# A change to a kernel

A Trainium2 kernel in raw Bass. Each change is traced through the code before it is run; then its result is given, and at the end why.

## The inputs

From the reference program:

~~~python
kernel_name = 'mk_prb_d1_jaxref_r8_114a4e'
~~~

The reference program's inputs, by name, type and shape:

~~~text
L0_attn_x: float32 [4, 512, 256]
L0_attn_wq: float32 [256, 2048]
L0_attn_w_down: float32 [256, 128]
L0_attn_w_up: float32 [128, 4096]
L0_attn_wo: float32 [2048, 256]
L0_ffn_gate_w: float32 [8, 256]
L0_ffn_w1: float32 [8, 256, 176]
L0_ffn_w2: float32 [8, 176, 256]
L0_ffn_w3: float32 [8, 256, 176]
L0_ffn_sw1: float32 [256, 176]
L0_ffn_sw2: float32 [176, 256]
L0_ffn_sw3: float32 [256, 176]
~~~

## The kernel

This version passes the check below. Parts that the changes do not touch are left out, as marked.

~~~python
from contextlib import ExitStack
import concourse.bass as bass
import numpy as np
from concourse import mybir
B, T, D = 4, 512, 256
H, DH, DL = 16, 128, 128
E, HID, TOP_K = 8, 176, 2
ROUTED_SCALE = 2.5
ROPE_BASE = 10000.0
EPS = 1e-5
SCALE = DH ** -0.5
P = 128
KD = D // P
NT = T // P
TT = B * NT
PAIRS = H // 2
HIDDEN = (E + 1) * HID
HTILES = -(-HIDDEN // P)
FPAIRS = -(-HTILES // 2)
# ... lines 20 to 25 stand in the diff
PER_GROUP = 2 * TOP_K
RTILES = (TOP_K * B * T + E * (P - 1)) // P
STILES = TT
FTILES = STILES + RTILES
F_AT = -3
GAPS = (STILES - 3, STILES - 2)
F_LAST = F_AT + FTILES - 1 + len(GAPS)
UP = 2 * HID
W13, W2C = KD * UP, 2 * D
FCOLS = W13 + W2C
PART = [slice(0, W13), slice(W13, FCOLS)]
# ... lines 37 to 43 left out
AX = mybir.AxisListType
WQ, WK, WUV, WO = 0, 512, 768, 1024
# ... lines 46 to 54 left out
def moe_attention_kernel(nc, x_d, attn_d, ffn_d, wdown_d, gate_d, cos_d, sin_d, mask_d, ident_d,
                         iota_d, sel_d, out_d):
    with ExitStack() as ctx:
        def sb(name, shape, dt=F32):
            return ctx.enter_context(nc.sbuf_tensor(name, shape, dt))
        def ps(name, shape):
            return ctx.enter_context(nc.psum_tensor(name, shape, F32))
        def sem(name):
            return ctx.enter_context(nc.semaphore(name))
        xs_d = nc.dram_tensor("xs_sorted", (RTILES * P, DX), F32).ap()
        ys_d = nc.dram_tensor("ys_tokens", (1 + TOP_K * TT * P, D), F32).ap()
        ws_d = nc.dram_tensor("expert_parts", (E, P, 2 * FCOLS), F32).ap()
        acc = sb("acc", [P, TT, D])
        xn_hi = sb("xn_hi", [P, KD, B * T], F32R)
        xn_lo = sb("xn_lo", [P, KD, B * T], F32R)
        ct_hi = sb("ct_hi", [P, B * T], F32R)
        ct_lo = sb("ct_lo", [P, B * T], F32R)
        c_hi = sb("c_hi", [P, TT, DL], F32R)
        c_lo = sb("c_lo", [P, TT, DL], F32R)
# ... lines 74 to 79 left out
        raw_f = sb("raw_f", [P, FCOLS])
        split = sb("split", [P, W13], F32R)
# ... lines 82 to 88 left out
        m_hi = sb("m_hi", [P, 2, 2 * D], F32R)
        m_lo = sb("m_lo", [P, 2, 2 * D], F32R)
# ... lines 91 to 99 left out
        nbias = sb("nbias", [P, 2, NT])
        sums = sb("sums", [P, 4, NT])
        rsum = sb("rsum", [P, 4, NT])
# ... lines 103 to 107 left out
        bn = sb("bn", [P, NT, 6])
        mv = sb("mv", [P, TT, 2])
# ... lines 110 to 116 stand in the diff
        steps_t = sb("steps_t", [P, 5, E])
        pick = sb("pick", [P, TOP_K, TT, E])
        best = sb("best", [P, TOP_K, TT])
        best_e = sb("best_e", [P, TT])
        topw = sb("topw", [P, TOP_K, TT])
        tsum = sb("tsum", [P, 2, TT])
        chosen = sb("chosen", [P, TT * E], BF16)
        before = sb("before", [P, P], BF16)
        ones = sb("ones", [P, P], BF16)
        tiles_of = sb("tiles_of", [P, 3, 2 * E])
        place = sb("place", [P, TOP_K, TT], I32)
        owner = sb("owner", [P, 40], I32)
# ... lines 129 to 132 left out
        u_bank = ps("u_acc", [P, T])
        qk_bank = ps("qk_proj", [P, T])
        f_bank = ps("ffn", [P, T])
        out_bank = [ps(f"out_acc{i}", [P, 2, D]) for i in range(2)]
        ld_x, ld_const = [sem(f"ld_x{b}") for b in range(B)], sem("ld_const")
        ld_table, ld_a = sem("ld_table"), sem("ld_a")
        ld_raw, st_part = sem("ld_raw"), [sem(f"st_part{n}") for n in range(3)]
        ld_xs, st_y = [sem(f"ld_xs{i}") for i in range(2)], [sem(f"st_y{i}") for i in range(2)]
        ld_w13, ld_w2 = sem("ld_w13"), sem("ld_w2")
        st_zero, st_rows, ld_rows = sem("st_zero"), sem("st_rows"), [sem(f"ld_rows{g}") for g in range(GROUPS)]
        st_out = sem("st_out")
        stats, var_ok, std_ok = sem("stats"), sem("var_ok"), sem("std_ok")
        inv_step = sem("inv_step")
# ... lines 146 to 153 stand in the diff
        ids_ok, ids2_ok, home_ok = sem("ids_ok"), sem("ids2_ok"), sem("home_ok")
        wa_hi_ok, wa_lo_ok = sem("wa_hi_ok"), sem("wa_lo_ok")
        m_ok, m_hi_ok, m_lo_ok = sem("m_ok"), sem("m_hi_ok"), sem("m_lo_ok")
        part_hi_ok, part_lo_ok = sem("part_hi_ok"), sem("part_lo_ok")
        sh_hi_ok, sh_lo_ok = sem("sh_hi_ok"), sem("sh_lo_ok")
        proj_ok, swap_ok = sem("proj_ok"), sem("swap_ok")
        cosm_ok, sinm_ok, rot_ok, rhi_ok, rlo_ok = ([sem(f"{n}_{x}") for x in "qk"] for n in (
            "cosm_ok", "sinm_ok", "rot_ok", "rhi_ok", "rlo_ok"))
        score_ok, max_ok, exp_ok, rsum_ok = sem("score_ok"), sem("max_ok"), sem("exp_ok"), sem("rsum_ok")
        pt_ok, pthi_ok, ptlo_ok = sem("pt_ok"), sem("pthi_ok"), sem("ptlo_ok")
        w_ok, uhi_ok, ulo_ok = sem("w_ok"), sem("uhi_ok"), sem("ulo_ok")
        d_ok, add_ok = sem("d_ok"), sem("add_ok")
        fx_ok, xshi_ok, xslo_ok = sem("fx_ok"), sem("xshi_ok"), sem("xslo_ok")
        hu_ok, th_ok, gated_ok, g_ok = sem("hu_ok"), sem("th_ok"), sem("gated_ok"), sem("g_ok")
# ... lines 168 to 183 stand in the diff
        back = [raw_f[:, n * D:n * D + D] for n in range(4)] + [raw_a[:, n * D:n * D + D] for n in range(6)] + [
            wt[:, n // 4, n % 4 * D:n % 4 * D + D].bitcast(F32) for n in range(6)]
        def f32(ap):
            return ap.bitcast(F32)
# ... lines 188 to 190 left out
        def flat(ap):
            return ap.rearrange("p t e -> p (t e)")
# ... lines 193 to 199 left out
        def ffn_tile(s):
            return s - F_AT - sum(g < s for g in GAPS) if F_AT <= s <= F_LAST and s not in GAPS else None
        def routed(f):
# ... lines 203 to 209 stand in the diff
            RAW_DMAS.append(RAW_DMAS[-1] + sum(len(cuts(e * HID + n, m, P)) for n, m in ((0, P), (P, HID - P))))
# ... lines 211 to 216 stand in the diff
            return range(n, n + SCATTERS.get(s, 0))
        BACK = {F_LAST + 3: (0, 1), F_LAST + 4: (2, 3), F_LAST + 5: (4, 5), F_LAST + 6: (6, 7)}
# ... lines 219 to 224 stand in the diff
            return f_bank if late(m) and j % 2 else pt_bank
        def back_steps(s):
# ... lines 227 to 229 left out
        def _(sp):
            def expert_up(e):
                up = raw_f[:, 0:W13].rearrange("p (k w n) -> p k w n", k=KD, w=2)
                for a, z in cuts(e * HID, HID, 2 * P):
                    for w, base in enumerate((W1, W3)):
# ... lines 235 to 238 left out
            def expert_down(e):
                for c in range(2):
                    first, rows = e * HID + c * P, min(P, HID - c * P)
                    for a, z in cuts(first, rows, P):
                        src = ffn_d[a // (2 * P)][a % P:a % P + z - a, W2 + a // P % 2 * D:W2 + a // P % 2 * D + D]
                        sp.dma_start(raw_f[a - first:z - first, W13 + c * D:W13 + c * D + D], src).then_inc(ld_raw, 16)
# ... lines 245 to 268 left out
            def expert_step(n):
                if n > 0:
                    to = ws_d[(n - 1) // 2].rearrange("p (a c) -> p a c", a=2)
# ... lines 272 to 283 left out
            def rows_in(t):
                if t >= RTILES:
                    return
                if t == 0:
                    sp.wait_ge(st_rows, 16 * TOP_K * TT)
# ... lines 289 to 293 left out
            def weights_in(t, part):
                if t >= RTILES:
                    return
# ... lines 297 to 303 stand in the diff
                    owner_reg[0] = sp.value_load(owner[0:1, t:t + 1], min_val=0, max_val=E - 1)
                    sp.wait_ge(hu_ok, f)
# ... lines 306 to 355 left out
        def _(pe):
            def product(out, pairs, start, stop, **kw):
                n = 0
                for (a_hi, a_lo), (b_hi, b_lo) in pairs:
                    for a, b in ((a_hi, b_hi), (a_hi, b_lo), (a_lo, b_hi)):
                        last = pe.matmul(out, a, b, start=start and n == 0,
                                         stop=stop and n == 3 * len(pairs) - 1, **kw)
                        n += 1
                return last
            def value_output(bank):
                for hp in range(2):
                    last = pe.matmul(bank[:, hp * D:hp * D + D], raw_a[:, WUV + hp * DL:WUV + hp * DL + DL],
                                     raw_a[:, WO + hp * D:WO + hp * D + D], start=True, stop=True)
                last.then_inc(m_ok, 1)
            def x_rows(b, k, bank):
                for i in range(NT):
                    pe.wait_ge(xn_ok, NT * b + i + 1)
                    last = pe.transpose(bank[:, i * P:i * P + P], xn[:, NT * b + i, k * P:k * P + P], ident[:, :])
                last.then_inc(xt_ok, 1)
            def x_of(b):
# ... lines 376 to 397 stand in the diff
                pe.matmul(rank_bank[:, 0:TT * E], before[:, :], chosen[:, :], start=True, stop=True)
                pe.matmul(rank_bank[:, TT * E:2 * TT * E], ones[:, :], chosen[:, :], start=True,
                          stop=True).then_inc(rank_ok, 1)
            pe.wait_ge(ld_const, 16 * N_CONST)
            for k in range(KD):
# ... lines 403 to 405 left out
            def project(m, which):
# ... lines 407 to 412 left out
                if m % 2 == 0 and m < 8:
                    pe.wait_ge(*((xlo_ok, KD * (b + 1)), (ctlo_ok, b + 1))[which])
                if which == 0:
                    if m == 0:
                        pe.wait_ge(xlo_ok, KD)
# ... lines 418 to 443 left out
            def transposes(m, j):
# ... lines 445 to 456 left out
                for i in range(j, NT):
                    a = PR_AT[i] + j * P
                    last = pe.transpose(turn_bank(m, j)[:, (i - j) * P:(i - j + 1) * P], probs[:, m % 2, a:a + P],
                                        ident[:, :])
                last.then_inc(pt_ok, 1)
            def weighted(m, j):
# ... lines 463 to 466 left out
                if m == 0:
                    pe.wait_ge(clo_ok, B)
# ... lines 469 to 471 left out
                last = product(u_bank[:, j * P:T], [((c_hi[:, t, :], c_lo[:, t, :]),
                                                     (pt_hi[:, a:a + n], pt_lo[:, a:a + n]))], j == 0, j == NT - 1)
                last.then_inc(w_ok, 1)
            def head_output(m, h):
# ... lines 476 to 478 left out
                if h == 0:
                    pe.wait_ge(ulo_ok, m + 1)
                    pe.wait_ge(m_lo_ok, m // 8 + 1)
                    if m % 8 == 3 and m // 8 + 1 < PAIRS:
# ... lines 483 to 489 stand in the diff
                c = slice(hp * D, hp * D + D)
                for n in range(2):
                    t = slice((2 * h + n) * P, (2 * h + n + 1) * P)
                    last = product(out_bank[h][:, n, :], [((u_hi[:, t], u_lo[:, t]), (m_hi[:, par, c], m_lo[:, par, c]))],
                                   n == 0, n == 1, skip_group_check=True)
                last.then_inc(d_ok, 1)
# ... lines 496 to 500 left out
            def sorted_rows(f):
# ... lines 502 to 506 left out
                for k in range(KD):
                    last = pe.transpose(f_bank[:, k * P:k * P + P], xs[:, t % 2, k * P:k * P + P], ident[:, :])
                last.then_inc(fx_ok, 1)
            def hidden(f):
# ... lines 511 to 525 left out
                product(f_bank[:, 0:UP], list(zip(x, w)), True, True).then_inc(hu_ok, 1)
            def hidden_rows(f):
# ... lines 528 to 530 left out
                for c in range(2):
                    last = pe.transpose(f_bank[:, c * P:c * P + P], g[:, c * P:c * P + P], ident[:, :])
                last.then_inc(gt_ok, 1)
            def expert_output(f):
# ... lines 535 to 542 left out
                product(f_bank[:, 0:D], list(zip(x, w)), True, True).then_inc(y_ok, 1)
            def batch_rows(s):
                b = pro_batch(s)
# ... lines 546 to 551 stand in the diff
                b = pro_batch(s)
                if b is None:
                    return
                if b == 0:
# ... lines 556 to 563 stand in the diff
                scores(s + 1, 0)
                weighted(s, 0)
# ... lines 566 to 577 left out
                if r == 3:
                    pe.wait_ge(ld_a, 16 * (q + 1))
                    pe.wait_ge(add_ok, NT * (s - 1) + 2)
# ... lines 581 to 595 left out
        def _(ac):
            def m_parts(p_count, parity, bank):
                ac.wait_ge(m_ok, p_count)
                ac.activation(m_hi[:, parity, :], bank, ACT.Copy).then_inc(m_hi_ok, 1)
            def x_high(b, k, bank):
                ac.wait_ge(xt_ok, KD * b + k + 1)
                ac.activation(xn_hi[:, k, b * T:b * T + T], bank[:, :], ACT.Copy).then_inc(xhi_ok, 1)
# ... lines 603 to 618 stand in the diff
            ac.activation(wa_hi[:, 0, :], raw_a[:, 0:WUV], ACT.Copy).then_inc(wa_hi_ok, 1)
            m_parts(1, 0, f_bank[:, :])
            std_of(1, slice(NT, TT))
            def batch_latents(b):
# ... lines 623 to 635 stand in the diff
                    last = ac.activation(wt[:, 0, c], raw_f[:, c], ACT.Copy)
                last.then_inc(sh_hi_ok, 1)
            def expert_parts(n):
                ac.wait_ge(ld_raw, 16 * RAW_DMAS[n + 1])
                need(ac, st_part[0], 16 * n)
                c = PART[n % 2]
                ac.activation(split[:, 0:c.stop - c.start], raw_f[:, c], ACT.Copy).then_inc(part_hi_ok, 1)
            def swap(m, which):
# ... lines 644 to 647 left out
                for half in range(2):
                    last = ac.activation(swapped[64 * half:64 * half + 64, which, :],
                                         qk_bank[64 - 64 * half:128 - 64 * half, :], ACT.Copy)
                last.then_inc(swap_ok, 1)
# ... lines 652 to 702 left out
            def result(f):
# ... lines 704 to 708 left out
                ac.activation(ysb[:, t % 2, :], f_bank[:, 0:D], ACT.Copy).then_inc(yev_ok, 1)
            def weights(s):
                q, r = prep(s)
                if r == 2:
                    need(ac, proj_ok, 16 * (q - 1))
                    ac.wait_ge(ld_a, 16 * (q + 1))
                    ac.activation(wa_hi[:, q % 2, :], raw_a[:, 0:WUV], ACT.Copy).then_inc(wa_hi_ok, 1)
                if r == 3:
                    need(ac, d_ok, 16 * (q - 1))
                    m_parts(q + 1, q % 2, out_bank[0][:, :, :].rearrange("p n d -> p (n d)"))
            for s in range(-LEAD, SLOTS):
                f, b, b1 = ffn_tile(s), pro_batch(s), pro_batch(s - 1)
                result(ffn_tile(s - 1))
                pt_parts(s, 2)
                exps(s + 1, 1)
# ... lines 724 to 731 stand in the diff
                rot_parts(s + 3, 0)
                pt_parts(s + 1, 0)
                if s > -LEAD:
# ... lines 735 to 741 left out
                for n in part_steps(s):
                    expert_parts(n)
                swap(s + 4, 0)
# ... lines 745 to 752 stand in the diff
        @block.gpsimd
        def _(pool):
            pool.memset(raw_f[:, W13 + D:FCOLS], 0.0).then_inc(zero_ok, 1)
            pool.memset(g[:, :], 0.0).then_inc(zero_ok, 1)
            pool.memset(u_lo[:, 0:DX].bitcast(U32), 0).then_inc(zero_ok, 1)
            pool.memset(scan[:, :, 0:TT + 1, :], 0.0).then_inc(const_ok, 1)
            pool.memset(tiles_of[:, :, 0:E], 0.0).then_inc(const_ok, 1)
            pool.memset(ones[:, :], 1.0).then_inc(const_ok, 1)
            pool.wait_ge(ld_const, 16 * N_CONST)
            pool.tensor_scalar(iota_e[:, :], iota[:, :], 1.0, -float(E), ALU.mult, ALU.add).then_inc(const_ok, 1)
            for n in range(2):
                pool.tensor_scalar(steps_r[:, n, :], iota[:, :], float(P), float(n * E * P), ALU.mult,
                                   ALU.add).then_inc(const_ok, 1)
            for n in range(5):
                pool.tensor_scalar(steps_t[:, n, :], iota[:, :], 1.0, float(n * E), ALU.mult,
                                   ALU.add).then_inc(const_ok, 1)
# ... lines 769 to 774 left out
            def shared_parts():
                pool.wait_ge(sh_hi_ok, 1)
                for c in PART:
                    last = pool.tensor_tensor(wt[:, 1, c], raw_f[:, c], f32(wt[:, 0, c]), ALU.subtract)
# ... lines 779 to 787 left out
            def rotate(m, which):
                if not exists(m):
                    return
                pool.wait_ge(cosm_ok[which], m + 1)
                pool.wait_ge(sinm_ok[which], m + 1)
                pool.tensor_tensor(rot[:, which, :], rot[:, which, :], swapped[:, which, :],
                                   ALU.add).then_inc(rot_ok[which], 1)
# ... lines 795 to 800 left out
            def scatter(n):
                k, t = divmod(n, TT)
                if n == 0:
                    pool.wait_ge(place_ok, 1)
                    pool.wait_ge(st_zero, 16 * 3)
                    pool.wait_ge(ids_ok, 1)
                if n == TT:
                    pool.wait_ge(st_rows, 16 * TT)
                    pool.tensor_scalar(xn[:, :, D:DX], xn[:, :, D:DX], 1.0, float(TT * P), ALU.mult,
                                       ALU.add).then_inc(ids2_ok, 1)
                    pool.wait_ge(ids2_ok, 1)
                pool.indirect_dma_start(out=xs_d, out_offset=bass.IndirectOffsetOnAxis(ap=place[:, k, t:t + 1], axis=0),
                                        in_=xn[:, t, :], in_offset=None).then_inc(st_rows, 16)
# ... lines 814 to 823 left out
            def row_homes(f):
                t = routed(f)
                if t is None:
                    return
# ... lines 828 to 845 stand in the diff
                if s == -LEAD + 1:
                    pool.tensor_scalar(before[:, :], mask[:, T - P:T], -1.0, None, ALU.is_lt).then_inc(const_ok, 1)
        @block.vector
        def _(ve):
            steps = {"route": 0, "inv": 0, "adds": 0, "shared": 0, "back": 0}
            def step(ins):
                steps["route"] += 1
                ins.then_inc(route_step, 1)
                ve.wait_ge(route_step, steps["route"])
            def variance(b):
                ve.wait_ge(ld_x[b], 16)
                need(ve, inv_step, b)
                for i in range(NT):
                    last = ve.bn_stats(bn[:, i, :], acc[:, NT * b + i, :])
                last.then_inc(stats, 1)
                ve.wait_ge(stats, b + 1)
                for i in range(NT):
                    last = ve.bn_aggr(mv[:, NT * b + i, :], bn[:, i, :])
                last.then_inc(inv_step, 1)
            def guarded(n, t, b):
                ve.wait_ge(inv_step, b)
                ve.tensor_scalar(rstd[:, 0, t], mv[:, t, 1], EPS, None, ALU.add).then_inc(var_ok, 1)
# ... lines 868 to 875 left out
            def normalised(b):
                for t in range(NT * b, NT * b + NT):
                    ve.tensor_scalar(xn[:, t, 0:D], acc[:, t, :], mv[:, t, 0:1],
                                     rstd[:, 0, t:t + 1], ALU.subtract, ALU.mult).then_inc(xn_ok, 1)
            def x_low(b, k, bank):
                ve.wait_ge(xhi_ok, KD * b + k + 1)
                ve.tensor_tensor(xn_lo[:, k, b * T:b * T + T], bank[:, :],
                                 f32(xn_hi[:, k, b * T:b * T + T]), ALU.subtract).then_inc(xlo_ok, 1)
            def latent_low(b, bank):
# ... lines 885 to 894 stand in the diff
                                 ALU.subtract).then_inc(m_lo_ok, 1)
            variance(0)
            guarded(0, slice(0, NT), 1)
# ... lines 898 to 905 stand in the diff
                x_low(0, k, s_bank[k])
            variance(2)
            variance(3)
            guarded(1, slice(NT, TT), B)
            m_parts(1, 0, f_bank[:, :])
            inverse_std(1, slice(NT, TT))
            normalised(1)
            def batch_latents(b):
# ... lines 914 to 920 stand in the diff
                ve.wait_ge(const_ok, 3 + 1 + 2 + 5)
                step(ve.tensor_scalar(below, mask[:, T - P:T], -1.0, None, ALU.is_ge))
# ... lines 923 to 935 stand in the diff
                of = (score, work)[k]
                step(ve.tensor_reduce(best[:, k, :], of[:, :, :], AX.X, ALU.max))
                step(ve.tensor_tensor(pick[:, k, :, :], of[:, :, :],
                                      best[:, k, :].unsqueeze(2).to_broadcast(all_t), ALU.is_equal))
                step(ve.tensor_tensor(pick[:, k, :, :], pick[:, k, :, :], numbers, ALU.mult))
            def route_pick(k):
                step(ve.tensor_reduce(best_e[:, :], pick[:, k, :, :], AX.X, ALU.min))
                step(ve.tensor_tensor(pick[:, k, :, :], numbers, best_e[:, :].unsqueeze(2).to_broadcast(all_t),
# ... lines 944 to 947 left out
                else:
                    ve.tensor_tensor(chosen[:, :].rearrange("p (t e) -> p t e", e=E), pick[:, 0, :, :],
                                     pick[:, 1, :, :], ALU.add).then_inc(chosen_ok, 1)
            def route_weights():
                step(ve.tensor_tensor(tsum[:, 0, :], best[:, 0, :], best[:, 1, :], ALU.add))
                step(ve.tensor_scalar(tsum[:, 0, :], tsum[:, 0, :], 1e-20, None, ALU.add))
                step(ve.reciprocal(tsum[:, 1, :], tsum[:, 0, :]))
                for k in range(TOP_K):
                    last = ve.scalar_tensor_tensor(out=topw[:, k, :], in0=best[:, k, :], scalar=0.5 * ROUTED_SCALE,
                                                   in1=tsum[:, 1, :], op0=ALU.mult, op1=ALU.mult)
                step(last)
# ... lines 959 to 1001 stand in the diff
                ve.wait_ge(swap_ok, 2 * m + which + 1)
                need(ve, rlo_ok[which], m)
                ve.tensor_tensor(rot[:, which, :], qk_bank[:, :], cos_t[:, :], ALU.mult).then_inc(cosm_ok[which], 1)
            def rotate(m, which):
                if not exists(m):
                    return
                ve.wait_ge(cosm_ok[which], m + 1)
                ve.wait_ge(sinm_ok[which], m + 1)
                ve.tensor_tensor(rot[:, which, :], rot[:, which, :], swapped[:, which, :],
                                 ALU.add).then_inc(rot_ok[which], 1)
            def row_max(m, i):
                if not exists(m):
                    return
                ve.wait_ge(score_ok, 4 * m + NT - i)
# ... lines 1016 to 1053 left out
            def expert_parts(n):
                ve.wait_ge(part_hi_ok, n + 1)
                c = PART[n % 2]
                ve.tensor_tensor(raw_f[:, c].bitcast(F32R), raw_f[:, c], f32(split[:, 0:c.stop - c.start]),
                                 ALU.subtract).then_inc(part_lo_ok, 1)
# ... lines 1059 to 1091 left out
            def add_routed(g):
                ve.wait_ge(ld_rows[g], 16 * PER_GROUP)
                need(ve, add_ok, steps["adds"])
                for k in range(TOP_K):
                    for i in range(2):
                        t = 2 * g + i
                        of = xn[:, t, 0:D] if k == 0 else back[t]
                        if k == 1:
                            ve.wait_ge(yadd_ok, steps["back"] + i + 1)
                        ve.scalar_tensor_tensor(out=acc[:, t, :], in0=of, scalar=topw[:, k, t:t + 1], in1=acc[:, t, :],
                                                op0=ALU.mult, op1=ALU.add).then_inc(yadd_ok, 1)
                steps["back"] += PER_GROUP
# ... lines 1104 to 1106 left out
            for s in range(-LEAD, SLOTS + 1):
                f, b, b1 = ffn_tile(s), pro_batch(s), pro_batch(s - 1)
                q, r = prep(s)
                row_max(s + 1, 0)
                pt_parts(s, 2)
# ... lines 1112 to 1118 stand in the diff
                    route_scores()
                    route_best(0)
                    route_pick(0)
                if s == PICK_AT + 1:
# ... lines 1123 to 1135 stand in the diff
                rotate(s + 3, 0)
                cos_product(s + 3, 1)
# ... lines 1138 to 1143 stand in the diff
                u_parts(s)
                add_group(s, MIDDLE)
                if r == 3:
                    m_parts(q + 1, q % 2, out_bank[0][:, :, :].rearrange("p n d -> p (n d)"))
                if s == PICK_AT + 1:
# ... lines 1149 to 1152 left out
                pt_parts(s + 1, 1)
                add_head(s, 0)
# ... lines 1155 to 1164 stand in the diff
                    if b + 1 < B:
                        normalised(b + 1)
                add_group(s, END)
def _pairs_of_heads(wq, w_up, wo):
    halves = np.concatenate([np.arange(0, DH, 2), np.arange(1, DH, 2)])
    blob = np.zeros((PAIRS, P, ATTN_COLS), wq.dtype)
    q = wq.reshape(KD, P, PAIRS, 2, DH)[..., halves]
    blob[:, :, WQ:WK] = q.transpose(2, 1, 0, 3, 4).reshape(PAIRS, P, -1)
    kv = w_up.reshape(DL, PAIRS, 2, 2, DH)
# ... lines 1174 to 1189 left out
def _constants():
# ... lines 1191 to 1197 left out
    owner = np.arange(FPAIRS * 2 * P) // HID
# ... lines 1199 to 1204 left out
def kernel(**inputs):
# ... lines 1206 to 1208 left out
    ins = {
# ... lines 1210 to 1225 left out
~~~

## The check

Each version is built for the chip and then run in the instruction-level simulator with its race detector on. The run must end, and the outputs must be finite and agree with the reference within bounds. A version can fail by a data race, a semaphore race, a deadlock, NaN or inf, wrong values, a read of memory that it has not written, or a refusal by the build. The simulator fills memory that was never written with NaN and refuses most reads of bytes that still belong to an earlier tile.

## Change 1, to the kernel above

~~~diff
--- before.py
+++ after.py
@@ -20,6 +20,7 @@
 SLOTS = H * B
 LEAD = 4
 CPARTS = 3
+GX = DL + E
 BIG = 1e30
 DX = D + 1
 GROUPS = TT // 2
@@ -110,7 +111,6 @@
         std = sb("std", [P, TT])
         rstd = sb("rstd", [P, 3, TT])
         gate_r = sb("gate_r", [P, KD, E])
-        gate = sb("gate", [P, KD, 2 * E], F32R)
         iota = sb("iota", [P, E])
         iota_e = sb("iota_e", [P, E])
         steps_r = sb("steps_r", [P, 2, E])
@@ -146,8 +146,9 @@
         xn_ok, xt_ok, xhi_ok, xlo_ok = sem("xn_ok"), sem("xt_ok"), sem("xhi_ok"), sem("xlo_ok")
         wd_hi_ok, wd_lo_ok = sem("wd_hi_ok"), sem("wd_lo_ok")
         ct_ok, cthi_ok, ctlo_ok = sem("ct_ok"), sem("cthi_ok"), sem("ctlo_ok")
-        c_ok, chi_ok, clo_ok = sem("c_ok"), sem("chi_ok"), sem("clo_ok")
-        logit_ok, lcopy_ok, lsum_ok, tanh_ok = sem("logit_ok"), sem("lcopy_ok"), sem("lsum_ok"), sem("tanh_ok")
+        c_ok, clo_ok = sem("c_ok"), sem("clo_ok")
+        tanh_ok = sem("tanh_ok")
+        pool_step, counts_ok, tiles_ok, owner_ok = sem("pool_step"), sem("counts_ok"), sem("tiles_ok"), sem("owner_ok")
         route_step, chosen_ok, rank_ok, rcopy_ok, place_ok = (sem("route_step"), sem("chosen_ok"), sem("rank_ok"),
                                                               sem("rcopy_ok"), sem("place_ok"))
         const_ok, zero_ok = sem("const_ok"), sem("zero_ok")
@@ -168,16 +169,16 @@
         gt_ok, ghi_ok, glo_ok = sem("gt_ok"), sem("ghi_ok"), sem("glo_ok")
         y_ok, yev_ok, ysh_ok, yadd_ok = sem("y_ok"), sem("yev_ok"), sem("ysh_ok"), sem("yadd_ok")
         N_CONST, N_TABLE = 4, 3
-        wd_hi = m_hi[:, 1, 0:D].rearrange("p (k n) -> p k n", k=KD)
-        wd_lo = m_lo[:, 1, 0:D].rearrange("p (k n) -> p k n", k=KD)
+        wd_hi = m_hi[:, 1, 0:KD * GX].rearrange("p (k n) -> p k n", k=KD)
+        wd_lo = m_lo[:, 1, 0:KD * GX].rearrange("p (k n) -> p k n", k=KD)
         wd_r = probs[:, 1, 0:D].rearrange("p (k n) -> p k n", k=KD)
         scan = xs[:, :, :].rearrange("p a d -> p (a d)")[:, 0:2 * 2 * TT * E].rearrange("p (a t e) -> p a t e", a=2, e=E)
         route_m = ysb[:, :, :].rearrange("p a d -> p (a d)")
-        logit = route_m[:, 0:2 * TT * E].rearrange("p (t e) -> p t e", t=TT)
         score, work = (route_m[:, n * TT * E:(n + 1) * TT * E].rearrange("p (t e) -> p t e", t=TT) for n in (2, 3))
         ranks_of = route_m[:, 0:2 * TT * E]
         latent_bank = rank_bank = out_bank[0][:, :, :].rearrange("p n d -> p (n d)")
-        logit_bank = out_bank[1][:, :, :].rearrange("p n d -> p (n d)")
+        rows_bank = out_bank[1][:, :, :].rearrange("p n d -> p (n d)")
+        three = u_bank[:, 0:3 * GX].rearrange("p (i n) -> p i n", i=3)
         zeros = u_lo[:, 0:DX].bitcast(F32)
         route_t = route_m[:, 0:40 * E].rearrange("p (t e) -> p t e", e=E)
         owner_f = route_m[:, 40 * E:40 * E + 40]
@@ -203,7 +204,7 @@
             return f - STILES if f is not None and f >= STILES else None
         def pro_batch(s):
             return s + LEAD + 1 if 0 <= s + LEAD + 1 < B else None
-        LOGITS_AT, PICK_AT, PLACE_AT = -1, 0, 2
+        PICK_AT, PLACE_AT = 0, 2
         RAW_DMAS = [0]
         for e in (E, *range(E)):
             RAW_DMAS.append(RAW_DMAS[-1] + 2 * len(cuts(e * HID, HID, 2 * P)))
@@ -211,6 +212,7 @@
         RAW_DMAS = RAW_DMAS[2:]
         def part_steps(s):
             return (s + 3,) if 0 <= s + 3 < 2 * E else ()
+        POOL_PARTS = (0,1,2,3,4,5)
         SCATTERS = {PLACE_AT + 1 + n: 3 + (n % 5 == 4) for n in range(10)}
         def scatter_steps(s):
             n = sum(m for at, m in SCATTERS.items() if at < s)
@@ -219,6 +221,8 @@
         EARLY, MIDDLE, END = range(3)
         ADDS = {(58, EARLY): 0, (59, EARLY): 1, (60, EARLY): 2, (61, EARLY): 3, (61, MIDDLE): 4, (62, EARLY): 5,
                 (62, MIDDLE): 6, (63, MIDDLE): 7}
+        def moves_rows(s):
+            return s in SCATTERS
         def late(m):
             return m > F_LAST + 1
         def turn_bank(m, j):
@@ -297,7 +301,7 @@
                 f = STILES + t
                 if part == 0:
                     if t == 0:
-                        sp.wait_ge(place_ok, 2)
+                        sp.wait_ge(owner_ok, 1)
                         sp.wait_ge(st_part[0], 16 * 2 * E)
                         sp.wait_ge(st_part[1], 16 * E)
                         sp.wait_ge(st_part[2], 16 * E)
@@ -376,22 +380,14 @@
                 return [(xn_hi[:, k, b * T:b * T + T], xn_lo[:, k, b * T:b * T + T]) for k in range(KD)]
             def latent(b, bank):
                 pe.wait_ge(xlo_ok, KD * (b + 1))
-                product(bank, [((wd_hi[:, k, :], wd_lo[:, k, :]), x_of(b)[k]) for k in range(KD)],
+                product(bank, [((wd_hi[:, k, 0:DL], wd_lo[:, k, 0:DL]), x_of(b)[k]) for k in range(KD)],
                         True, True).then_inc(ct_ok, 1)
-            def latent_rows(b, bank):
+            def latent_rows(b):
                 for i in range(NT):
                     x = [(hi[:, i * P:i * P + P], lo[:, i * P:i * P + P]) for hi, lo in x_of(b)]
-                    last = product(bank[:, i * P:i * P + P], [(x[k], (wd_hi[:, k, :], wd_lo[:, k, :])) for k in range(KD)],
-                                   True, True)
+                    last = product(three[:, i, :] if i < 3 else rows_bank[:, 0:GX],
+                                   [(x[k], (wd_hi[:, k, :], wd_lo[:, k, :])) for k in range(KD)], True, True)
                 last.then_inc(c_ok, 1)
-            def logits(b):
-                for i in range(NT):
-                    t = b * T + i * P
-                    c = (NT * b + i) * 2 * E
-                    for j, (a, k) in enumerate((a, k) for a in (xn_hi, xn_lo) for k in range(KD)):
-                        last = pe.matmul(logit_bank[:, c:c + 2 * E], a[:, k, t:t + P], gate[:, k, :],
-                                         start=j == 0, stop=j == 3)
-                last.then_inc(logit_ok, 1)
             def ranks():
                 pe.wait_ge(chosen_ok, 1)
                 pe.wait_ge(add_ok, 2)
@@ -483,7 +479,7 @@
                         pe.wait_ge(m_lo_ok, m // 8 + 2)
                 if m == 0:
                     pe.wait_ge(ctlo_ok, B)
-                    pe.wait_ge(lcopy_ok, 1)
+                    pe.wait_ge(tanh_ok, B)
                 if m == PICK_AT + 1 and h == 0:
                     pe.wait_ge(rcopy_ok, 1)
                 need(pe, add_ok, NT * (m - 1) + 2 * h + 2)
@@ -546,6 +542,7 @@
                 if b is None:
                     return
                 pe.wait_ge(clo_ok, b)
+                pe.wait_ge(tanh_ok, b)
                 x_rows(b, 0, u_bank)
                 x_rows(b, 1, pt_bank)
             def batch_latents(s):
@@ -556,8 +553,7 @@
                     pe.wait_ge(wd_lo_ok, 2)
                 need(pe, ctlo_ok, b)
                 latent(b, latent_bank)
-                latent_rows(b, u_bank)
-                logits(b)
+                latent_rows(b)
             for s in range(-LEAD, SLOTS):
                 f = ffn_tile(s)
                 q, r = prep(s)
@@ -603,16 +599,20 @@
             def latent(b, bank):
                 ac.wait_ge(ct_ok, b + 1)
                 ac.activation(ct_hi[:, b * T:b * T + T], bank, ACT.Copy).then_inc(cthi_ok, 1)
-            def latent_rows(b, bank):
+            def latent_rows(b):
                 ac.wait_ge(c_ok, b + 1)
-                ac.activation(flat(c_hi[:, NT * b:NT * b + NT, :]), bank[:, :], ACT.Copy).then_inc(chi_ok, 1)
+                t = NT * b + 3
+                ac.activation(c_hi[:, NT * b:t, :], three[:, :, 0:DL], ACT.Copy)
+                ac.activation(c_hi[:, t, :], rows_bank[:, 0:DL], ACT.Copy)
+                ac.activation(score[:, NT * b:t, :], three[:, :, DL:GX], ACT.Tanh, scale=0.5)
+                ac.activation(score[:, t, :], rows_bank[:, DL:GX], ACT.Tanh, scale=0.5).then_inc(tanh_ok, 1)
             def std_of(n, t):
                 ac.wait_ge(var_ok, n + 1)
                 ac.activation(std[:, t], rstd[:, 0, t], ACT.Sqrt).then_inc(std_ok, 1)
             std_of(0, slice(0, NT))
             ac.wait_ge(ld_const, 16 * N_CONST)
-            ac.activation(wd_hi, wd_r, ACT.Copy).then_inc(wd_hi_ok, 1)
-            ac.activation(gate[:, :, 0:E], gate_r[:, :, :], ACT.Copy).then_inc(wd_hi_ok, 1)
+            ac.activation(wd_hi[:, :, 0:DL], wd_r, ACT.Copy).then_inc(wd_hi_ok, 1)
+            ac.activation(wd_hi[:, :, DL:GX], gate_r[:, :, :], ACT.Copy).then_inc(wd_hi_ok, 1)
             for k in range(KD):
                 x_high(0, k, s_bank[k])
             ac.wait_ge(ld_a, 16)
@@ -623,13 +623,7 @@
                 if b is None:
                     return
                 latent(b, latent_bank)
-                latent_rows(b, u_bank)
-            def copy_logits():
-                ac.wait_ge(logit_ok, B)
-                ac.activation(flat(logit), logit_bank[:, 0:TT * 2 * E], ACT.Copy).then_inc(lcopy_ok, 1)
-            def gate_scores():
-                ac.wait_ge(lsum_ok, 1)
-                ac.activation(flat(score), flat(score), ACT.Tanh, scale=0.5).then_inc(tanh_ok, 1)
+                latent_rows(b)
             def shared_parts():
                 ac.wait_ge(ld_raw, 16 * RAW_DMAS[0])
                 for c in PART:
@@ -724,8 +718,6 @@
                 sorted_parts(f)
                 exps(s + 1, 0)
                 pt_parts(s, 3)
-                if s == PICK_AT:
-                    gate_scores()
                 swap(s + 3, 1)
                 exps(s + 2, 3)
                 tanh(f)
@@ -745,8 +737,6 @@
                 if s == -LEAD:
                     shared_parts()
                     batch_latents(b1)
-                if s == LOGITS_AT:
-                    copy_logits()
                 if b is not None:
                     x_high(b, 0, u_bank)
                     x_high(b, 1, pt_bank)
@@ -828,18 +818,72 @@
                 pool.wait_ge(ld_xs[t % 2], 16 * (t // 2 + 1))
                 need(pool, st_y[t % 2], 16 * (t // 2 - 1))
                 pool.tensor_copy(home[:, t % 4:t % 4 + 1], xs[:, t % 2, D:DX]).then_inc(home_ok, 1)
+            def expert_parts(n):
+                pool.wait_ge(part_hi_ok, n + 1)
+                c = PART[n % 2]
+                pool.tensor_tensor(raw_f[:, c].bitcast(F32R), raw_f[:, c], f32(split[:, 0:c.stop - c.start]),
+                                   ALU.subtract).then_inc(part_lo_ok, 1)
+            steps = {"pool": 0}
+            def step(ins):
+                steps["pool"] += 1
+                ins.then_inc(pool_step, 1)
+                pool.wait_ge(pool_step, steps["pool"])
+            all_t = [P, TT, E]
+            count = ranks_of[:, TT * E:].rearrange("p (t e) -> p t e", e=E)
+            rank = ranks_of[:, 0:TT * E].rearrange("p (t e) -> p t e", e=E)
+            ends = tiles_of[:, 1, E:2 * E]
+            def place_counts():
+                pool.wait_ge(rcopy_ok, 1)
+                step(pool.tensor_copy(scan[:, 0, TT + 1:2 * TT, :], count[:, 0:TT - 1, :]))
+                for n, d in enumerate((1, 2, 4, 8)):
+                    step(pool.tensor_tensor(scan[:, (n + 1) % 2, TT:2 * TT, :], scan[:, n % 2, TT:2 * TT, :],
+                                            scan[:, n % 2, TT - d:2 * TT - d, :], ALU.add))
+                pool.tensor_tensor(best_e[:, 0:E], scan[:, 0, 2 * TT - 1, :], count[:, TT - 1, :],
+                                   ALU.add).then_inc(counts_ok, 1)
+                step(pool.tensor_tensor(score[:, :, :], scan[:, 0, TT:2 * TT, :], rank, ALU.add))
+            def place_rows():
+                pool.wait_ge(tiles_ok, 1)
+                for to, of, d in ((1, 0, 1), (2, 1, 2), (1, 2, 4)):
+                    step(pool.tensor_tensor(tiles_of[:, to, E:2 * E], tiles_of[:, of, E:2 * E],
+                                            tiles_of[:, of, E - d:2 * E - d], ALU.add))
+                step(pool.tensor_tensor(tiles_of[:, 2, E:2 * E], ends, tiles_of[:, 0, E:2 * E], ALU.subtract))
+                step(pool.tensor_scalar(tiles_of[:, 2, E:2 * E], tiles_of[:, 2, E:2 * E], float(P), 0.0, ALU.mult,
+                                        ALU.add))
+                step(pool.tensor_tensor(work[:, :, :], tiles_of[:, 2, E:2 * E].unsqueeze(1).to_broadcast(all_t),
+                                        score[:, :, :], ALU.add))
+                half = route_m[:, 0:TOP_K * TT * 4].rearrange("p (k t e) -> p k t e", k=TOP_K, t=TT)
+                for k in range(TOP_K):
+                    last = pool.tensor_tensor(pick[:, k, :, :], pick[:, k, :, :], work[:, :, :], ALU.mult)
+                step(last)
+                step(pool.tensor_tensor(half, pick[:, :, :, 0:4], pick[:, :, :, 4:8], ALU.add))
+                step(pool.tensor_tensor(half[:, :, :, 0:2], half[:, :, :, 0:2], half[:, :, :, 2:4], ALU.add))
+                step(pool.tensor_tensor(tsum[:, :, :].unsqueeze(3), half[:, :, :, 0:1], half[:, :, :, 1:2], ALU.add))
+                pool.tensor_copy(place[:, :, :], tsum[:, :, :]).then_inc(place_ok, 1)
             for s in range(-LEAD, SLOTS):
                 q, r = prep(s)
+                if s == -LEAD:
+                    pool.wait_ge(xn_ok, 2 * NT)
                 sin_product(s + 3, 1)
-                rotate(s + 3, 1)
+                if moves_rows(s):
+                    for n in scatter_steps(s)[:2]:
+                        scatter(n)
+                else:
+                    rotate(s + 3, 1)
                 rot_parts(s + 3, 0)
                 rot_parts(s + 3, 1)
                 sin_product(s + 4, 0)
                 if s == -LEAD:
                     shared_parts()
+                for n in part_steps(s):
+                    if n in POOL_PARTS:
+                        expert_parts(n)
+                if s == PLACE_AT - 1:
+                    place_counts()
+                if s == PLACE_AT:
+                    place_rows()
                 if r == 2:
                     weights_low(q)
-                for n in scatter_steps(s):
+                for n in scatter_steps(s)[2:]:
                     scatter(n)
                 result_home(ffn_tile(s - 1))
                 row_homes(ffn_tile(s + 1))
@@ -885,10 +929,12 @@
                 ve.wait_ge(cthi_ok, b + 1)
                 ve.tensor_tensor(ct_lo[:, b * T:b * T + T], bank,
                                  f32(ct_hi[:, b * T:b * T + T]), ALU.subtract).then_inc(ctlo_ok, 1)
-            def latent_rows(b, bank):
-                ve.wait_ge(chi_ok, b + 1)
-                ve.tensor_tensor(flat(c_lo[:, NT * b:NT * b + NT, :]), bank[:, :],
-                                 f32(flat(c_hi[:, NT * b:NT * b + NT, :])), ALU.subtract).then_inc(clo_ok, 1)
+            def latent_rows(b):
+                ve.wait_ge(tanh_ok, b + 1)
+                t = NT * b + 3
+                ve.tensor_tensor(c_lo[:, NT * b:t, :], three[:, :, 0:DL], f32(c_hi[:, NT * b:t, :]), ALU.subtract)
+                ve.tensor_tensor(c_lo[:, t, :], rows_bank[:, 0:DL], f32(c_hi[:, t, :]),
+                                 ALU.subtract).then_inc(clo_ok, 1)
             def m_parts(p_count, parity, bank):
                 ve.wait_ge(m_hi_ok, p_count)
                 ve.tensor_tensor(m_lo[:, parity, :], bank, f32(m_hi[:, parity, :]),
@@ -898,8 +944,8 @@
             inverse_std(0, slice(0, NT))
             normalised(0)
             ve.wait_ge(wd_hi_ok, 2)
-            ve.tensor_tensor(wd_lo, wd_r, f32(wd_hi), ALU.subtract).then_inc(wd_lo_ok, 1)
-            ve.tensor_tensor(gate[:, :, E:2 * E], gate_r[:, :, :], f32(gate[:, :, 0:E]),
+            ve.tensor_tensor(wd_lo[:, :, 0:DL], wd_r, f32(wd_hi[:, :, 0:DL]), ALU.subtract).then_inc(wd_lo_ok, 1)
+            ve.tensor_tensor(wd_lo[:, :, DL:GX], gate_r[:, :, :], f32(wd_hi[:, :, DL:GX]),
                              ALU.subtract).then_inc(wd_lo_ok, 1)
             variance(1)
             for k in range(KD):
@@ -914,7 +960,7 @@
                 if b is None:
                     return
                 latent_low(b, latent_bank)
-                latent_rows(b, u_bank)
+                latent_rows(b)
             ve.wait_ge(ld_table, 16 * N_TABLE)
             def row_ids():
                 below = route_m[:, 0:P]
@@ -923,13 +969,10 @@
                 step(ve.tensor_reduce(first_id[:, :], below, AX.X, ALU.add))
                 ve.tensor_scalar(xn[:, :, D], steps_r[:, :, :].rearrange("p n e -> p (n e)"), first_id[:, 0:1],
                                  None, ALU.add).then_inc(ids_ok, 1)
-            def route_sums():
-                ve.wait_ge(lcopy_ok, 1)
-                ve.tensor_tensor(score[:, :, :], logit[:, :, 0:E], logit[:, :, E:2 * E], ALU.add).then_inc(lsum_ok, 1)
             all_t = [P, TT, E]
             numbers = iota_e[:, :].unsqueeze(1).to_broadcast(all_t)
             def route_scores():
-                ve.wait_ge(tanh_ok, 1)
+                ve.wait_ge(tanh_ok, B)
                 ve.wait_ge(const_ok, 3 + 1 + 2 + 5)
                 step(ve.tensor_scalar(score[:, :, :], score[:, :, :], 0.5, 0.5, ALU.mult, ALU.add))
             def route_best(k):
@@ -959,43 +1002,20 @@
             def copy_ranks():
                 ve.wait_ge(rank_ok, 1)
                 ve.tensor_copy(ranks_of, rank_bank[:, 0:2 * TT * E]).then_inc(rcopy_ok, 1)
-            rank = ranks_of[:, 0:TT * E].rearrange("p (t e) -> p t e", e=E)
-            count = ranks_of[:, TT * E:].rearrange("p (t e) -> p t e", e=E)
             ends = tiles_of[:, 1, E:2 * E]
-            def place_counts():
-                ve.wait_ge(rcopy_ok, 1)
-                step(ve.tensor_copy(scan[:, 0, TT + 1:2 * TT, :], count[:, 0:TT - 1, :]))
-                for n, d in enumerate((1, 2, 4, 8)):
-                    step(ve.tensor_tensor(scan[:, (n + 1) % 2, TT:2 * TT, :], scan[:, n % 2, TT:2 * TT, :],
-                                          scan[:, n % 2, TT - d:2 * TT - d, :], ALU.add))
             def place_tiles():
-                step(ve.tensor_tensor(best_e[:, 0:E], scan[:, 0, 2 * TT - 1, :], count[:, TT - 1, :], ALU.add))
-                ve.tensor_tensor(score[:, :, :], scan[:, 0, TT:2 * TT, :], rank, ALU.add)
+                ve.wait_ge(counts_ok, 1)
                 step(ve.tensor_tensor(work[:, :, :], best_e[:, 0:E].unsqueeze(1).to_broadcast(all_t),
                                       flat(steps_r[:, :, :]).unsqueeze(2).to_broadcast(all_t), ALU.is_gt))
-                step(ve.tensor_reduce(tiles_of[:, 0, E:2 * E], work[:, :, :].rearrange("p t e -> p e t"), AX.X, ALU.add))
-            def place_starts():
-                for to, of, d in ((1, 0, 1), (2, 1, 2), (1, 2, 4)):
-                    step(ve.tensor_tensor(tiles_of[:, to, E:2 * E], tiles_of[:, of, E:2 * E],
-                                          tiles_of[:, of, E - d:2 * E - d], ALU.add))
-                step(ve.tensor_tensor(tiles_of[:, 2, E:2 * E], ends, tiles_of[:, 0, E:2 * E], ALU.subtract))
-                step(ve.scalar_tensor_tensor(out=work[:, :, :],
-                                             in0=tiles_of[:, 2, E:2 * E].unsqueeze(1).to_broadcast(all_t),
-                                             scalar=float(P), in1=score[:, :, :], op0=ALU.mult, op1=ALU.add))
-            def place_rows():
-                for k in range(TOP_K):
-                    last = ve.tensor_tensor(pick[:, k, :, :], pick[:, k, :, :], work[:, :, :], ALU.mult)
-                step(last)
-                for k in range(TOP_K):
-                    last = ve.tensor_reduce(tsum[:, k, :], pick[:, k, :, :], AX.X, ALU.add)
-                step(last)
-                ve.tensor_copy(place[:, :, :], tsum[:, :, :]).then_inc(place_ok, 1)
+                ve.tensor_reduce(tiles_of[:, 0, E:2 * E], work[:, :, :].rearrange("p t e -> p e t"), AX.X,
+                                 ALU.add).then_inc(tiles_ok, 1)
             def place_owners():
                 all_o = [P, 40, E]
+                ve.wait_ge(place_ok, 1)
                 step(ve.tensor_tensor(route_t, flat(steps_t[:, :, :]).unsqueeze(2).to_broadcast(all_o),
                                       ends.unsqueeze(1).to_broadcast(all_o), ALU.is_ge))
                 step(ve.tensor_reduce(owner_f, route_t, AX.X, ALU.add))
-                ve.tensor_scalar(owner[:, :], owner_f, float(E - 1), None, ALU.min).then_inc(place_ok, 1)
+                ve.tensor_scalar(owner[:, :], owner_f, float(E - 1), None, ALU.min).then_inc(owner_ok, 1)
             def cos_product(m, which):
                 if not exists(m):
                     return
@@ -1112,7 +1132,8 @@
                 add_shared(ffn_tile(s - 1))
                 add_head(s - 1, 1)
                 for n in part_steps(s - 1):
-                    expert_parts(n)
+                    if n not in POOL_PARTS:
+                        expert_parts(n)
                 add_group(s, EARLY)
                 sorted_parts(f)
                 if s == PICK_AT:
@@ -1123,13 +1144,10 @@
                     route_best(1)
                     route_pick(1)
                 if s == PLACE_AT:
-                    place_counts()
                     place_tiles()
-                if s == PLACE_AT + 1:
-                    place_starts()
-                    place_rows()
-                if s == PLACE_AT + 2:
+                if s == GAPS[0] - 1:
                     place_owners()
+                if s == GAPS[0]:
                     route_weights()
                 pt_parts(s, 3)
                 row_max(s + 2, 3)
@@ -1138,6 +1156,8 @@
                 gate_h(f)
                 gate_up(f)
                 row_max(s + 2, 2)
+                if moves_rows(s):
+                    rotate(s + 3, 1)
                 pt_parts(s + 1, 0)
                 if s > -LEAD:
                     batch_latents(b1)
@@ -1155,10 +1175,8 @@
                 cos_product(s + 4, 0)
                 if s == -LEAD:
                     batch_latents(b1)
-                if s == LOGITS_AT - 1:
+                if s == PICK_AT - 1:
                     row_ids()
-                if s == LOGITS_AT:
-                    route_sums()
                 if b is not None:
                     x_low(b, 0, u_bank)
                     x_low(b, 1, pt_bank)
~~~

### Trace

1. Hunks in order.
   - GX = 136 is added, and the SBUF tensor `gate` goes.
   - `chi_ok`, `logit_ok`, `lcopy_ok`, `lsum_ok` go. `pool_step`, `counts_ok`, `tiles_ok`, `owner_ok` come.
   - `wd_hi`/`wd_lo` widen to 272 columns of `m_hi`/`m_lo[:, 1]`. `rows_bank` is out_bank[1]; `three` is u_bank columns 0:408.
   - POOL_PARTS and `moves_rows` are added. SP waits on `owner_ok`.
   - PE: `logits` goes, `latent_rows` gives 136 columns, and `tanh_ok` waits are added.
   - ACT: two copies and two Tanh per batch.
   - Pool: an `xn_ok` wait, expert parts 0 to 5, `place_counts`, `place_rows`, and scatters moved.
   - VE: `latent_rows` in two parts, place steps removed, `place_owners` at slot 12, `route_weights` at 13, `rotate(s + 3, 1)` in slots 3 to 12, `row_ids` at -1.

2. Weights. `wd_hi[:, :, 0:DL]` comes from `wd_r` and columns 128:136 from `gate_r`, each with a `wd_hi_ok`; VE waits for 2 and writes both ranges of `wd_lo`; PE waits `wd_lo_ok` 2. 272 is within the 512 columns of parity 1, and the printed prologue `m_parts(1, 0, ...)` uses parity 0. Every byte read is written.

3. PSUM shape. Is a matmul across a bank edge? Row tiles 0 to 2 take columns 0:136, 136:272, 272:408, and tile 3 takes rows_bank 0:136; a bank has 512. Each `product` runs start to stop before the next group. The Trainium skill's PSUM page says first_mm clears bits over the bank, not data, so finished groups keep their values.

4. Are the banks reused too soon? PE signals `c_ok`; ACT does four reads, the last incrementing `tanh_ok`; VE waits `tanh_ok` b+1, so its reads follow ACT's, and then `clo_ok`. PE's next batch waits `clo_ok` b and `tanh_ok` b in `batch_rows` before `x_rows` into u_bank, and rows_bank is rewritten later still. For m = 0, `weighted` waits `clo_ok` B before any head output uses out_bank[1]. ACT is strict FIFO, so the last increment covers c_hi too. No two engines meet in a bank.

5. Score. Batches write `score` rows 4b to 4b+3, which is route_m columns 256:384; VE `route_scores` waits `tanh_ok` B = 4. `row_ids` uses route_m columns 0:128, so the move to slot -1 touches no score byte; `ids_ok` still precedes the scatter at slot 3. The logits lose the lo*lo term, as every `product` does; that is a small rounding change.

6. Pool's first wait is `xn_ok` 8. VE reaches it with `normalised(0)` and `normalised(1)`, four increments each, before its loop. The printed VE prologue waits on ACT, through it on PE, and on loads; lines 769 to 774 of pool's prologue are left out, but they come before this wait. No cycle shows.

7. Expert parts on pool. Part n = s+3, so n = 0 at s = -3 and n = 5 at s = 2. VE takes n = 6 at its s = 4 through `part_steps(s - 1)`. Each is done once, for 16 in all. Can VE's increment overtake pool's? VE's part 6 waits `part_hi_ok` 7; ACT reaches that only after `need(ac, st_part[0], 16 * n)` = 96. ACT also overwrites the single `split` there, which the subtract of part 5 reads, so its wait for `ld_raw`, the load of part 6, must already follow that subtract. SP's store lines are left out; the rewritten engine keeps the same signal. An F32R output on pool is already used by `shared_parts` into `wt`, which `back` bitcasts to F32.

8. Does pool block ACT in a slot? ACT does `expert_parts(n)` before `swap(s + 4, 0)`; pool waits for its part in the same slot, after its sine work. Both sides go forward.

9. `place_counts` at pool slot 1. It waits `rcopy_ok`, which follows chosen, rank and copy, so VE's uses of `pick`, `best_e` and `score` precede it. It reads scan zeros from pool's own memset; VE's `const_ok` 11 wait (3+1+2+5) lies in that chain. Four scan steps alternate halves 0→1→0→1→0 and end in half 0, the half read. `best_e` gets counts, then `counts_ok`. `ranks_of` is SBUF, so pool touches no PSUM.

10. `place_tiles` at VE slot 2 waits `counts_ok`, writes `work`, steps, reduces into tiles_of[:, 0] and signals `tiles_ok`. Pool slot 2 waits that. Is there a cycle, since pool first does `rot_parts(5, 0)`, which needs VE's `rotate(5, 0)` after `place_tiles`? `counts_ok` came in pool slot 1, so VE is free to go on; it closes.

11. `place_rows` arithmetic. With d = 1, 2, 4 the ends land in tiles_of[:, 1]. Starts times 128 plus score give `work`. `half` is [P,2,16,4], 128 columns, over the rank bytes already consumed by a stepped op. The 8 → 4 → 2 → 1 adds equal the old reduce. Each dependent op is behind a `pool_step` wait, which answers the skill's warning that consecutive Pool instructions are no barrier between cores. At most three free dimensions appear, and the shapes agree.

12. `place_owners` at slot 12 waits `place_ok` 1 before overwriting route_m 0:360 and reading `ends`. `route_weights` at slot 13 reuses `tsum` after that wait. Does SP now stall too long? Among its next waits, `st_part[2]` 128 needs part 15, which VE does at slot 13, later than `owner_ok`. Routed tile 16 runs at slot 15, so ysb results come after the owner read.

13. Scatter and rotate. SCATTERS covers slots 3 to 12, 32 in total; `[:2]` and `[2:]` keep the order. At n = 16 pool waits `st_rows` 256, all issued. VE then makes `rotate(6..15, 1)` and pool the others. Two engines increment `rot_ok[1]`: at m = 6, VE's `rotate` waits `cosm_ok[1]` 7, whose `cos_product` needs `rlo_ok[1]` 6, which follows the earlier rotate. The same chain orders the handover back at m = 16. Pool's `rot_parts(s + 3, 1)` waits for VE in the same slot; the printed VE work before it needs scores and gates of that slot, nothing from pool's later lines.

14. Semaphores: four removed, four added. No printed wait uses a removed name, and the printed `place_ok` 2 is replaced.

15. Weighing. Certain faults: none found. The riskiest access is pool's rewriting of `score`, `pick` and `best_e` that VE used, closed by `pool.wait_ge(rcopy_ok, 1)`; the next is the shared `part_lo_ok`, closed by the `ld_raw` wait in ACT. The remaining doubt lies in left-out SP and PE lines. The forecast is that the version passes.

Verdict before the run: it passes the check (chance of passing: 77 in 100).

### Result

The version passed the check.

## Why change 1 passed

A near version failed with a data race:

~~~text
PsumBankConflict: PSUM bank conflict (core 0): DVE READ(u_acc) and the earlier Activation READ(u_acc) both use PSUM bank 3, partitions 0-31, and nothing orders them: the earlier instruction is Activation instruction #16 and engine DVE is only synchronized with Activation instructions through #15.
Prior Instruction I-7881 : ACT Activation out=[dt.float32@ysb_set+256:[[512, 128], [1, 24]]] in=[dt.float32@u_acc_set+128:[[512, 128], [136, 3], [1, 8]], 0, 0.5, 0] func=ActivationFunctionType.Tanh 
[cut]
~~~

From that version to this one (the hunks that bear on the fault; 7 others are left out):

~~~diff
--- before.py
+++ after.py
@@ -147,6 +147,7 @@
         wd_hi_ok, wd_lo_ok = sem("wd_hi_ok"), sem("wd_lo_ok")
         ct_ok, cthi_ok, ctlo_ok = sem("ct_ok"), sem("cthi_ok"), sem("ctlo_ok")
-        c_ok, chi_ok, clo_ok = sem("c_ok"), sem("chi_ok"), sem("clo_ok")
+        c_ok, clo_ok = sem("c_ok"), sem("clo_ok")
         tanh_ok = sem("tanh_ok")
+        pool_step, counts_ok, tiles_ok, owner_ok = sem("pool_step"), sem("counts_ok"), sem("tiles_ok"), sem("owner_ok")
         route_step, chosen_ok, rank_ok, rcopy_ok, place_ok = (sem("route_step"), sem("chosen_ok"), sem("rank_ok"),
                                                               sem("rcopy_ok"), sem("place_ok"))
@@ -602,5 +604,5 @@
                 t = NT * b + 3
                 ac.activation(c_hi[:, NT * b:t, :], three[:, :, 0:DL], ACT.Copy)
-                ac.activation(c_hi[:, t, :], rows_bank[:, 0:DL], ACT.Copy).then_inc(chi_ok, 1)
+                ac.activation(c_hi[:, t, :], rows_bank[:, 0:DL], ACT.Copy)
                 ac.activation(score[:, NT * b:t, :], three[:, :, DL:GX], ACT.Tanh, scale=0.5)
                 ac.activation(score[:, t, :], rows_bank[:, DL:GX], ACT.Tanh, scale=0.5).then_inc(tanh_ok, 1)
@@ -881,5 +931,5 @@
                                  f32(ct_hi[:, b * T:b * T + T]), ALU.subtract).then_inc(ctlo_ok, 1)
             def latent_rows(b):
-                ve.wait_ge(chi_ok, b + 1)
+                ve.wait_ge(tanh_ok, b + 1)
                 t = NT * b + 3
                 ve.tensor_tensor(c_lo[:, NT * b:t, :], three[:, :, 0:DL], f32(c_hi[:, NT * b:t, :]), ALU.subtract)
~~~

After the change, as before it, ACT and VE read the same PSUM banks for each batch, and ACT's Tanh reads are new there: ACT copies `three[:, :, 0:DL]` and applies Tanh to `three[:, :, DL:GX]`, while VE subtracts from `three[:, :, 0:DL]`. Different columns do not help, because `three` lies in one bank of u_acc. The skill's PSUM page states the rule: two engines must not access one bank and 32-partition quadrant at once, reads against reads included. The message applies the same rule.

What keeps it right is `ve.wait_ge(tanh_ok, b + 1)`, whose increment is on the last of ACT's four reads, `rows_bank[:, DL:GX]`.

In the near version VE waited `ve.wait_ge(chi_ok, b + 1)`, and `chi_ok` was incremented by the second copy, before both Tanh instructions. The message fits: I-7881 is the Tanh over `[136, 3], [1, 8]` of u_acc, Activation instruction #16, and DVE is synchronized only through #15, which is likely that second copy. The VE side is cut; it is likely the first subtract in `latent_rows`. The second Tanh and second subtract were likewise unordered in the other bank (not run). On trn2 the skill reports such a read pair raising PSUM_COLLISION and mostly returning wrong data; the near version was not run on a chip.

The trace in hindsight. The forecast was right. Step 4 decided it: VE's reads wait for `tanh_ok`, which ACT raises after its fourth read, so the two engines never read u_acc or rows_bank together. One detail of step 6 is false: `xn_ok` 8 is not pool's first wait, since its printed prologue already has `pool.wait_ge(ld_const, 16 * N_CONST)`; it is the first wait of pool's loop, and the conclusion stands. Recounted: `score` is columns 256:384, `half` takes 128 columns, scatters total 32, part 15 falls to VE at slot 13, and tile 16, the first routed one, runs at slot 15. Step 15 ranks pool's rewriting of `score`, `pick` and `best_e` as riskiest; the near version broke at the bank pair of step 4, but the diff adds `pool_step` only after it, so it likely lacked pool's rewriting and does not test that ranking. Step 6 (pool's prologue) and step 7 (SP's stores, the body of `need`) rested partly on left-out lines, as did part of step 13; the pass settles those doubts for the simulator only.

To carry over. When a change adds a further read of a PSUM bank on one engine, check that what another engine waits on before touching the same quadrant of that bank shows the last such access complete (for example, a semaphore raised by that access or by a later compute instruction of that engine, directly or through a third engine that has waited for it), even if both only read and in different columns.
